# A change to a kernel

A Trainium2 kernel in raw Bass. Each change is traced through the code before it is run; then its result is given, and at the end why.

## The inputs

The reference program's inputs, by name, type and shape:

~~~text
x: float32 [3125, 32]
src: int32 [53125]
dst: int32 [53125]
edge_attr_10: float32 [53125, 10]
edge_attr_16: float32 [53125, 16]
edge_attr_3: float32 [53125, 3]
edge_weight: float32 [53125]
edge_weight1: float32 [53125, 1]
L0_gnn_W1m: float32 [80, 64]
L0_gnn_b1m: float32 [64]
L0_gnn_W2m: float32 [64, 32]
L0_gnn_b2m: float32 [32]
L0_gnn_W1u: float32 [64, 64]
L0_gnn_b1u: float32 [64]
L0_gnn_W2u: float32 [64, 32]
L0_gnn_b2u: float32 [32]
L1_gnn_Wl: float32 [3, 32, 256]
L1_gnn_bl: float32 [3, 256]
L1_gnn_Wr: float32 [3, 32, 256]
L1_gnn_br: float32 [3, 256]
L1_gnn_att: float32 [3, 8, 32]
L1_gnn_conv_bias: float32 [3, 32]
L1_gnn_bn_gamma: float32 [3, 32]
L1_gnn_bn_beta: float32 [3, 32]
L2_gnn_W1: float32 [10, 16]
L2_gnn_W2: float32 [16, 896]
L3_gnn_W1: float32 [3, 32, 32]
L3_gnn_bias1: float32 [32]
L3_gnn_gamma1: float32 [32]
L3_gnn_beta1: float32 [32]
L3_gnn_W2: float32 [3, 32, 32]
L3_gnn_bias2: float32 [32]
L3_gnn_gamma2: float32 [32]
L3_gnn_beta2: float32 [32]
~~~

## The kernel

This version passes the check below. Parts that the changes do not touch are left out, as marked.

~~~python
import concourse.bass as bass
from concourse import mybir
from concourse.alu_op_type import AluOpType as ALU
from contextlib import ExitStack
import itertools
import numpy as np
F32, I32, BF16, U8, F16 = mybir.dt.float32, mybir.dt.int32, mybir.dt.bfloat16, mybir.dt.uint8, mybir.dt.float16
ACT = mybir.ActivationFunctionType
AX = mybir.AxisListType
N, D, E = 3125, 32, 53125
PN, BN = 125, 25
R, J, W = 16, 1, 128
Q, G = 4, 4
C = -(-E // (R * W))
RW = C * W
EP = R * RW
T = R * J
FW = G * W
H = 8
DS = D + H
SR, ZD = EP + 128 * BN, 7
BIG = 1.0e30
# ... lines 23 to 27 left out
G1, G2 = 7, 4
NB = G1 * G2
def went(n, back=0):
    return n + 1 + CREDIT - back
def after(eng, sem, count):
    if count > 0:
        eng.wait_ge(sem, count)
class Mem:
    pass
class Step:
    def __init__(self, nc, name):
        self.nc, self.name, self.stack, self.semaphores = nc, name, ExitStack(), []
# ... lines 40 to 48 left out
    def sb(self, name, shape, dt=F32):
        return self.stack.enter_context(self.nc.sbuf_tensor(f"{self.name}_{name}", shape, dt))
    def ps(self, name, shape, dt=F32):
        return self.stack.enter_context(self.nc.psum_tensor(f"{self.name}_ps_{name}", shape, dt))
# ... lines 53 to 58 left out
def allocate(nc, ctx, a):
    m = Mem()
    def sb(name, shape, dt):
        return ctx.enter_context(nc.sbuf_tensor(name, shape, dt))
    m.ident = sb("ident", [128, 128], F32)
    m.keep = sb("keep", [128, G, RW], U8)
# ... lines 65 to 67 left out
    m.last = sb("last_edge", [128, BN], I32)
# ... lines 69 to 75 left out
    m.rows = sb("last_rows", [128, BN, D], F32)
    m.ones = sb("ones_over_n", [PN, PN], F32)
    m.table = nc.dram_tensor("node_table", [N, D], F32).ap()
    m.starts = nc.dram_tensor("starts_dram", [SR, DS], F32).ap()
    m.wide = nc.dram_tensor("node_wide_table", [N, DS], F32).ap()
# ... lines 81 to 84 left out
    m.grp_n = nc.dram_tensor("group_natural", [C, Q, FW], F16).ap()
    m.plc_n = nc.dram_tensor("place_natural", [C, Q, FW], BF16).ap()
    m.ew_n = nc.dram_tensor("weight_natural", [C, Q, FW], F32).ap()
    m.groups = sb("pick_groups", [PN, G1], F32)
    m.place = sb("pick_place", [128, 1], F32)
    m.stack = sb("pick_stack", [128, D], F32)
    m.a = a
    return m
def link(eng, sem, count, ins):
    count[0] += 1
    ins.then_inc(sem, 1)
    eng.wait_ge(sem, count[0])
def graph_step(nc, m):
    a = m.a
    with Step(nc, "graph") as st:
        sb = st.sb
# ... lines 101 to 131 left out
        groups = [list(range(b, min(b + 4, BN))) for b in range(0, BN, 4)]
# ... lines 133 to 174 left out
            def step(ins):
                link(dve, s["chain"], n, ins)
# ... lines 177 to 263 left out
def links_step(nc, m):
    BLOCKS = [(b, min(128, C * T - b)) for b in range(0, C * T, 128)]
    with Step(nc, "links") as st:
        sb = st.sb
        s = st.sems("chain", "ordered", "turned", "copied", "stored")
        src, hi, grp = sb("src", [128, C * T]), sb("hi", [128, C * T]), sb("grp", [128, C * T])
# ... lines 270 to 276 left out
            def step(ins):
                link(dve, s["chain"], n, ins)
# ... lines 279 to 308 left out
        def _(sp):
            for v, to in enumerate((m.ew_n, m.grp_n, m.plc_n)):
                rows = to.rearrange("c q (g w) -> (c q g) w", w=W)
# ... lines 312 to 315 left out
def norm_step(nc, m, name):
    with Step(nc, name) as st:
# ... lines 318 to 325 left out
            def step(ins):
                link(dve, s["chain"], n, ins)
# ... lines 328 to 340 left out
        @block.scalar
# ... lines 342 to 347 stand in the diff
        border = st.sb("border", [R, DS])
# ... lines 349 to 353 left out
        def _(sp):
            sp.dma_start(m.table.rearrange("(p b) f -> p (b f)", b=BN), m.h[:, :]).then_inc(s["table_stored"], 16)
# ... lines 356 to 374 left out
def collect_step(nc, m, name, sums, rows, to=None):
# ... lines 376 to 407 left out
        last = dve.tensor_tensor_scan(to[:, g, :], m.keep[:, g, c * W:(c + 1) * W], new[:, g, :], before[:, g, W - 1:W],
                                      ALU.mult, ALU.add)
# ... lines 410 to 412 left out
        eng.sem_inc(s[n], CREDIT)
# ... lines 414 to 425 stand in the diff
        xs = [sb(f"xs{k}", [128, G, W]) for k in range(2)]
        xd = [sb(f"xd{k}", [128, G, W]) for k in range(2)]
        hid = [sb(f"hid{k}", [128, 2, FW]) for k in range(2)]
        msg = [sb(f"msg{k}", [128, G, W]) for k in range(2)]
        sc = [sb(f"sc{k}", [128, G, W]) for k in range(2)]
        ob = [sb(f"ob{k}", [128, R * D]) for k in range(2)]
        w1s, w1d = sb("w1s", [128, 2, 128]), sb("w1d", [128, 2, 128])
        w1e = sb("w1e", [Q * 16, 2, 128])
# ... lines 434 to 439 stand in the diff
        ps_m = ps("m", [128, FW])
        ps_s = ps("s", [128, G, 128])
        block = st.block()
        n_w = 4 * Q + 2 + Q
        @block.sync
        def _(sp):
            def load(c):
                k = c % DEEP
                after(sp, s["dst_turned"], c - DEEP + 1)
                sp.dma_start(starts[k][:, :, :], m.starts_chunks[c]).then_inc(s[f"starts_loaded{k}"], 16)
# ... lines 450 to 455 stand in the diff
                p, rr = q // 2, q % 2
# ... lines 457 to 461 left out
            for rr in range(2):
# ... lines 463 to 473 stand in the diff
        def _(pool):
            pool.memset(w1s[:, :, :], 0.0)
# ... lines 476 to 487 stand in the diff
            for t in range(C + 2):
                if t < C:
                    act.wait_ge(s["src_turned"], t + 1)
                    after(act, s["u_made"], t - 1)
                    act.activation(xs[t % 2][:, :, :], ps_xs[:, :, :], ACT.Copy).then_inc(s["src_copied"], 1)
# ... lines 493 to 499 left out
                if 0 <= t - 2 < C:
# ... lines 501 to 505 left out
                    act.wait_ge(s["sums_turned"], c + 1)
                    after(act, s[f"sums_stored{c % 2}"], 16 * (c // 2))
# ... lines 508 to 520 stand in the diff
                for g in range(G):
                    last = pe.transpose(ps_xd[:, g, :], starts[k][:, g * Q:(g + 1) * Q, :].rearrange("p q f -> p (q f)"), m.ident[:, :])
                last.then_inc(s["dst_turned"], 1)
            def hidden(c):
                k = c % DEEP
                pe.wait_ge(s["src_copied"], c + 1)
# ... lines 527 to 539 left out
            def sums(c):
                pe.wait_ge(s["msg_scanned"], c + 1)
                after(pe, s["sums_copied"], c)
# ... lines 543 to 559 stand in the diff
            for t in range(C + 2):
# ... lines 561 to 565 left out
                if 0 <= t - 2 < C:
                    c = t - 2
                    dve.wait_ge(s["msg_ready"], c + 1)
# ... lines 569 to 574 stand in the diff
    with Step(nc, "mp_update") as st:
        sb = st.sb
        ps = st.ps
        s = st.sems("w_loaded", "joined", "transposed", "copied", "hidden_made", "hidden_ready", "out_made", "added", "bias_added")
# ... lines 579 to 587 left out
        ps_o = ps("ps_o", [PN, 2, 512])
        groups = [list(range(g, min(g + GB, BN))) for g in range(0, BN, GB)]
# ... lines 590 to 669 left out
          .then_inc(s["stat_out"], 1)
# ... lines 671 to 677 stand in the diff
    g.keep_pen = st.sb("keep_pen", [128, RW], BF16)
# ... lines 679 to 687 left out
    g.rep = st.sb("rep", [3 * Q * H, 2, Q, 128], BF16)
    g.logits = st.sb("logits", [128, RW])
    g.top = st.sb("top", [128, RW + 1])
    g.lse = st.sb("lse", [128, RW])
    g.h_t = st.sb("h_t", [D, BN, PN])
    g.rows = st.sb("rows", [128, BN, DS])
# ... lines 694 to 697 left out
def gat_prepare_step(nc, m, g):
    with Step(nc, "gat_prepare") as st:
# ... lines 700 to 714 left out
            def step(ins):
                link(dve, s["chain"], n, ins)
# ... lines 717 to 744 left out
        def _(pe):
            pe.wait_ge(s["head_ready"], 1)
            pe.transpose(ps_h[:, :], g.of_head[:, :], m.ident[:, :]).then_inc(s["head_t_made"], 1)
            pe.wait_ge(s["flags_ready"], 1)
            pe.matmul(ps_f[:, :, :], g.of_head[:, :], flags[:, :, :], start=True, stop=True).then_inc(s["flags_small"], 1)
# ... lines 750 to 765 stand in the diff
# ... lines 766 to 768 left out
        own = sb("own", [128, W])
        high = sb("high", [128, W])
        prev = sb("prev", [128, W])
# ... lines 772 to 780 stand in the diff
# ... lines 781 to 783 left out
# ... lines 784 to 800 stand in the diff
        def _(sp):
            def load(c):
                k = c % DEEP
# ... lines 804 to 817 stand in the diff
            sp.dma_start(att[:, :], a.att[layer].rearrange("h o -> (h o)").partition_broadcast(128)).then_inc(s["w_loaded"], 16)
            for half in range(2):
                sp.dma_start(attc[:, half:half + 1], a.att[layer].rearrange("(t h) o -> t (h o)", t=2)[half].unsqueeze(1),
# ... lines 821 to 825 left out
            for v, b in enumerate((a.bl[layer].rearrange("(h o) -> h o", h=H), a.br[layer].rearrange("(h o) -> h o", h=H), a.att[layer])):
# ... lines 827 to 852 stand in the diff
                act.wait_ge(s["src_turned"], c + 1)
                after(act, s[f"values_stored{c % DEEP}"], 16 * (c // DEEP))
                after(act, s["logits_made"], c - DEEP + 1)
                act.activation(xs[c % DEEP][:, :, :], ps_xs[:, :, :], ACT.Copy).then_inc(s["src_copied"], 1)
# ... lines 857 to 863 left out
            def raise_(c):
                act.wait_ge(s["args_ready"], c + 1)
                after(act, s["summed"], c - 1)
                act.activation(exps[c % 2][:, :, :], args[c % 2][:, :, :], ACT.Exp).then_inc(s["exps_made"], 1)
# ... lines 868 to 878 left out
        def _(pe):
            def take_in(c):
# ... lines 881 to 883 left out
# ... lines 884 to 912 stand in the diff
# ... lines 913 to 917 left out
                for q in range(Q):
                    pe.matmul(ps_u[q][:, :, :], wr[32 * q:32 * q + 32, 128 * half:128 * half + 128],
                              xd[c % 2][32 * q:32 * q + 32, :, :], start=False, stop=True).then_inc(s["u_made"], 1)
# ... lines 921 to 927 stand in the diff
                    pe.matmul(ps_l[32 * j:32 * j + 32, 0:W], lin_d[:, :], xd[c % 2][:, j, :], start=False, stop=False)
                for t in range(2 * Q):
                    pe.wait_ge(s["u_bent"], 2 * Q * c + t + 1)
                    for j in range(G):
# ... lines 932 to 986 stand in the diff
# ... lines 987 to 989 left out
            dve.wait_ge(s["w_loaded"], 16 * n_w)
# ... lines 991 to 1013 left out
            def soften(c):
                cs = slice(c * W, (c + 1) * W)
# ... lines 1016 to 1022 stand in the diff
                step(dve.tensor_tensor(prev[:, :], g.top[:, cs], g.keep_pen[:, cs], ALU.add))
                step(dve.tensor_tensor(prev[:, :], prev[:, :], own[:, :], ALU.max))
                after(dve, s["exps_made"], c - 1)
                dve.tensor_tensor(args[c % 2][:, 0, :], prev[:, :], g.top[:, now], ALU.subtract)
                dve.tensor_tensor(args[c % 2][:, 1, :], g.logits[:, cs], g.top[:, now], ALU.subtract).then_inc(s["args_ready"], 1)
            def add_up(c):
                cs = slice(c * W, (c + 1) * W)
                ex = exps[c % 2]
                dve.wait_ge(s["exps_made"], c + 1)
                step(dve.tensor_tensor(kept[:, :], ex[:, 0, :], g.keep[:, cs], ALU.mult))
                step(dve.tensor_tensor(begun[:, :], ex[:, 0, :], kept[:, :], ALU.subtract))
                step(dve.tensor_tensor(begun[:, :], begun[:, :], ex[:, 1, :], ALU.add))
                step(dve.tensor_tensor_scan(g.lse[:, cs], kept[:, :], begun[:, :], 0.0 if c == 0 else g.lse[:, c * W - 1:c * W],
# ... lines 1036 to 1050 stand in the diff
            add_up(C - 1)
def gat_softmax_step(nc, m, g, layer):
    with Step(nc, f"gat_softmax{layer}") as st:
        sb, ps = st.sb, st.ps
# ... lines 1055 to 1092 left out
        def _(dve):
            n = [0]
            def step(ins):
                link(dve, s["chain"], n, ins)
# ... lines 1097 to 1144 left out
            step(dve.scalar_tensor_tensor(g.lse[:, :], g.head_pen[:, :], carry[:, 1:2], g.lse[:, :], ALU.add, ALU.max))
def gat_messages_step(nc, m, g, layer):
    a = m.a
# ... lines 1148 to 1154 stand in the diff
                    "first_made", "rest_made", "second_made", "third_made", "parts_moved0", "parts_moved1", "y_made", "y_copied",
                    "spread", "spread_copied", "own_turned", "own_copied", "weighted", "weighted_pool", "heads_added", "scanned", "sums_turned", "sums_copied",
                    "sums_stored0", "sums_stored1")
        xs = [sb(f"values{k}", [128, G, W]) for k in range(DEEP)]
        parts = [sb(f"parts{k}", [128, 3, PW], BF16) for k in range(2)]
        al = [sb(f"spread{k}", [3 * Q * H, G, PW], BF16) for k in range(2)]
        y = [sb(f"y{t}", [128, FW]) for t in range(2 * Q)]
        wx = [sb(f"weighted{t}", [128, FW]) for t in range(2 * Q)]
        sc = [sb(f"sc{k}", [128, G, W]) for k in range(2)]
# ... lines 1164 to 1175 stand in the diff
            return t in (2, 6)
        def by_vector(c, t):
# ... lines 1178 to 1185 stand in the diff
                    eng.wait_ge(s["weighted_pool"], by_pool(c, t))
                else:
                    eng.wait_ge(s["weighted"], by_vector(c, t))
# ... lines 1189 to 1195 left out
        def _(sp):
# ... lines 1197 to 1200 left out
            def move(p):
                k, w = p % 2, columns(p)
                if p >= 2:
                    sp.wait_ge(s["spread"], (PIECES[p - 2][0] + PIECES[p - 2][1]) * NT)
# ... lines 1205 to 1216 left out
            for c in range(C):
# ... lines 1218 to 1220 left out
                if c >= 1:
                    sp.wait_ge(s["sums_copied"], c)
                    sp.dma_start(g.sums_chunks[c - 1], ob[(c - 1) % 2][:, :, :].rearrange("p r f -> p (r f)")).then_inc(s[f"sums_stored{(c - 1) % 2}"], 16)
                if c + DEEP < C:
                    load(c + DEEP)
            sp.wait_ge(s["sums_copied"], C)
            sp.dma_start(g.sums_chunks[C - 1], ob[(C - 1) % 2][:, :, :].rearrange("p r f -> p (r f)")).then_inc(s[f"sums_stored{(C - 1) % 2}"], 16)
# ... lines 1228 to 1230 left out
        def _(pe):
            def project(c, half):
                if half == 0:
                    pe.wait_ge(s[f"values_loaded{c % DEEP}"], 16 * (c // DEEP + 1))
                for q in range(Q):
# ... lines 1236 to 1266 stand in the diff
                for q in range(Q):
                    t = half * Q + q
                    wait_weighted(pe, c, t)
                    last = pe.matmul(ps_m[32 * q:32 * q + 32, :, :], g.mean[:, :], wx[t][:, :], start=(half == 0), stop=(half == 1))
# ... lines 1271 to 1280 stand in the diff
            for c in range(C):
# ... lines 1282 to 1299 left out
        def _(dve):
            def shifted(p):
                w = columns(p)
                dve.tensor_tensor(weights(p), weights(p), g.lse[:, PIECES[p][0] * W:PIECES[p][0] * W + w], ALU.subtract).then_inc(s["shifted"], 1)
            def rest(p):
                k, w = p % 2, columns(p)
                dve.wait_ge(s["first_made"], p + 1)
                dve.tensor_tensor(weights(p), weights(p), parts[k][:, 0, 0:w], ALU.subtract).then_inc(s["rest_made"], 1)
            def third(p):
                k, w = p % 2, columns(p)
# ... lines 1310 to 1319 stand in the diff
                after(dve, s["scanned"], c)
                scan_groups(dve, m, sc[c % 2], ps_m, sc[1 - c % 2], c).then_inc(s["scanned"], 1)
            for p in range(2):
                shifted(p)
            dve.memset(sc[1][:, :, :], 0.0).then_inc(s["state_zeroed"], 1)
# ... lines 1325 to 1343 left out
        def _(act):
            def raise_(p):
# ... lines 1346 to 1350 left out
                act.activation(parts[k][:, 0, 0:w], weights(p), ACT.Copy).then_inc(s["first_made"], 1)
            def second(p):
                k, w = p % 2, columns(p)
                act.wait_ge(s["rest_made"], p + 1)
                act.activation(parts[k][:, 1, 0:w], weights(p), ACT.Copy).then_inc(s["second_made"], 1)
            def take_y(c, t):
                act.wait_ge(s["y_made"], c * NT + t + 1)
# ... lines 1358 to 1374 stand in the diff
                second(p)
# ... lines 1376 to 1402 left out
def gat_self_step(nc, m, g, layer):
    a = m.a
    GB = 4
    groups = [list(range(b, min(b + GB, BN))) for b in range(0, BN, GB)]
    with Step(nc, f"gat_self{layer}") as st:
        sb, ps = st.sb, st.ps
# ... lines 1409 to 1416 left out
        ps_u = ps("u", [128, 4, 512])
        ps_l = ps("l", [PN, BN, H])
# ... lines 1419 to 1488 left out
def gat_norm_step(nc, m, g, layer):
    a = m.a
    with Step(nc, f"gat_norm{layer}") as st:
        sb = st.sb
        s = st.sems("w_loaded", "v_made", "v_used", "own_shifted", "own_made", *bn_sems())
# ... lines 1494 to 1497 left out
        weighted = sb("weighted", [PN, 2, 2, H * D])
# ... lines 1499 to 1513 left out
            def step(ins):
                link(dve, s["chain"], n, ins)
# ... lines 1516 to 1583 left out
        last = dve.tensor_tensor_scan(to[:, g, :], m.keep[:, g, bass.ds(c * W, W)], new[:, g, :], before[:, g, W - 1:W],
                                      ALU.mult, ALU.add)
# ... lines 1586 to 1595 left out
        last = pe.transpose(ps_s[:, j, :], sc[k][:, j, :], m.ident[:, :])
# ... lines 1597 to 1607 left out
UP = 112
# ... lines 1609 to 1623 left out
        sb, ps = st.sb, st.ps
# ... lines 1625 to 1692 left out
            def step(ins):
                link(dve, s["chain"], n, ins)
# ... lines 1695 to 1713 left out
    DEEP = 4
    with Step(nc, "equi_edges") as st:
        sb, ps = st.sb, st.ps
        s = st.sems("ids_copied", "src_rows0", "src_rows1", "starts_loaded0", "starts_loaded1", "dst_turned", "x_scanned", "pool_turn", *tail_sems(), "state_zeroed", "x_back", "a_copied", "x_left", "projected", "a_ready",
                    "a_transposed", "at_copied", "pad_zeroed", "g_made", "g_weighed", "g_halved", "g_added", "acted", "spread", "ftr_ready", "chain")
        rows = [sb(f"rows{k}", [128, R, D]) for k in range(2)]
# ... lines 1720 to 1724 left out
        at = [sb(f"inputs_t{k}", [UP, Q, 128]) for k in range(2)]
        prod = [sb(f"prod{k}", [128, K2 * OUT2]) for k in range(DEEP)]
# ... lines 1727 to 1731 left out
        sc = [sb(f"sc{k}", [128, G, W]) for k in range(2)]
        ob = [sb(f"ob{k}", [128, R * D]) for k in range(2)]
# ... lines 1734 to 1737 left out
        ps_s = ps("s", [128, G, 128])
# ... lines 1739 to 2018 left out
        sb, ps = st.sb, st.ps
# ... lines 2020 to 2023 left out
        rows = [sb(f"rows{k}", [128, R, D]) for k in range(2)]
        wrows = [sb(f"wrows{k}", [128, R, D]) for k in range(2)]
        grp = [sb(f"grp{k}", [PN, Q, FW], F16) for k in range(2)]
        plc = [sb(f"plc{k}", [128, Q, FW], BF16) for k in range(2)]
        wts = [sb(f"wts{k}", [128, FW]) for k in range(2)]
        mask = [sb(f"mask{b}", [PN, Q, FW], BF16) for b in range(G1)]
        prod = [sb(f"prod{q}", [128, FW]) for q in range(Q)]
        msg = sb("msg", [128, G, W])
        sc = [sb(f"sc{k}", [128, G, W]) for k in range(2)]
        ob = [sb(f"ob{k}", [128, R * D]) for k in range(2)]
        rest = sb("rest", [PN, BN * D])
        ps_p = ps("p", [128, Q, FW])
        ps_r = ps("r", [128, G, W])
        ps_g = ps("g", [128, G, W])
        ps_s = [ps(f"s{k}", [128, G, 128]) for k in range(2)]
# ... lines 2039 to 2084 left out
            link(dve, s["part_made"], n, dve.tensor_copy(parts[0], x))
            link(dve, s["part_made"], n, dve.tensor_tensor(rest3, x, parts[0], ALU.subtract))
            link(dve, s["part_made"], n, dve.tensor_copy(parts[1], rest3))
            dve.tensor_tensor(parts[2], rest3, parts[1], ALU.subtract).then_inc(s["table_made"], 1)
# ... lines 2089 to 2099 left out
            def select(i, q):
                if q == 0:
                    dve.wait_ge(s[f"places_loaded{i % 2}"], 16 * (i // 2 + 1))
                    after(dve, s["reduced"], i)
                dve.wait_ge(s["picked"], i * Q + q + 1)
                dve.scalar_tensor_tensor(prod[q][:, :], plc[i % 2][:, q, :], m.place[:, 0:1], ps_p[:, q, :],
                                         ALU.is_equal, ALU.mult).then_inc(s["selected"], 1)
# ... lines 2107 to 2147 left out
            def pick(i, b):
                pe.wait_ge(s["mask_made"], i * G1 + b + 1)
                for q in range(Q):
                    if b == 0:
                        after(pe, s["selected"], (i - 1) * Q + q + 1)
                    for v in range(3):
                        last = pe.matmul(ps_p[:, q, :], table[:, v, b * 128:(b + 1) * 128], mask[b][:, q, :],
                                         start=(b == 0 and v == 0), stop=(b == G1 - 1 and v == 2))
                    if b == G1 - 1:
                        last.then_inc(s["picked"], 1)
                if b < G1 - 1:
                    last.then_inc(s["mask_used"], 1)
# ... lines 2160 to 2197 left out
        sb, ps = st.sb, st.ps
        s = st.sems("w_loaded", "transposed", "copied", "mixed", *bn_sems())
# ... lines 2200 to 2206 left out
        ps_o = ps("o", [PN, 2, 512])
        groups = [list(range(t, min(t + 4, BN))) for t in range(0, BN, 4)]
# ... lines 2209 to 2235 left out
            def step(ins):
                link(dve, s["chain"], n, ins)
# ... lines 2238 to 2259 left out
        table = st.sb("pick_table", [PN, 3, NB * D], BF16)
# ... lines 2261 to 2334 left out
~~~

## The check

Each version is built for the chip and then run in the instruction-level simulator with its race detector on. The run must end, and the outputs must be finite and agree with the reference within bounds. A version can fail by a data race, a semaphore race, a deadlock, NaN or inf, wrong values, a read of memory that it has not written, or a refusal by the build. The simulator fills memory that was never written with NaN and refuses most reads of bytes that still belong to an earlier tile.

## Change 1, to the kernel above

~~~diff
--- before.py
+++ after.py
@@ -342,6 +342,7 @@
         def _(act):
             act.wait_ge(s["var_ready"], 1)
             act.activation(var[:, :], var[:, :], ACT.Sqrt).then_inc(s["std_ready"], 1)
+PERIOD = 4
 def publish_step(nc, m, name):
     with Step(nc, name) as st:
         s = st.sems("rows_ready", "table_stored", "rows_scattered", "border_rows", "border_stored")
@@ -414,12 +415,16 @@
 def mp_edges_step(nc, m):
     a = m.a
     DEEP = 3
+    gathered = [c for c in range(C) if c % PERIOD]
+    PICKS = Q * len(range(0, C, PERIOD))
+    LEAD = Q
     with Step(nc, "mp_edges") as st:
         sb, ps = st.sb, st.ps
         s = st.sems("w_zeroed", "w_loaded", "state_zeroed", *[f"src_rows{k}" for k in range(DEEP)],
                     *[f"starts_loaded{k}" for k in range(DEEP)], *[f"ef_loaded{k}" for k in range(DEEP)],
                     "src_turned", "dst_turned", "src_copied", "dst_scanned", "u_made", "hidden_ready", "msg_made", "msg_ready",
-                    "msg_scanned", "sums_turned", "sums_copied", "sums_stored0", "sums_stored1")
+                    "msg_scanned", "sums_turned", "sums_copied", "sums_stored0", "sums_stored1", "part_made", "table_made",
+                    "groups_loaded0", "groups_loaded1", "places_loaded0", "places_loaded1", "mask_made", "picked", "selected")
         rows = [sb(f"rows{k}", [128, R, D]) for k in range(DEEP)]
         starts = [sb(f"starts{k}", [128, R, D]) for k in range(DEEP)]
         ef = [sb(f"ef{k}", [Q * 16, G, W]) for k in range(DEEP)]
@@ -434,6 +439,13 @@
         w2 = sb("w2m", [128, 2, 128])
         b1 = sb("b1m", [128, 1])
         b2 = sb("b2m", [128, 1])
+        table = sb("table", [PN, 3, NB * D], BF16)
+        grp = [sb(f"grp{k}", [PN, FW], F16) for k in range(2)]
+        plc = [sb(f"plc{k}", [128, FW], BF16) for k in range(2)]
+        mask = [[sb(f"mask{k}_{b}", [PN, FW], BF16) for b in range(G1)] for k in range(2)]
+        prod = sb("prod", [128, Q, FW])
+        rest = sb("rest", [PN, BN * D])
+        ps_p = [ps(f"p{k}", [128, FW]) for k in range(2)]
         ps_xs = ps("xs", [128, G, W])
         ps_xd = ps("xd", [128, G, W])
         ps_u = ps("u", [128, 2, FW])
@@ -450,6 +462,14 @@
                 after(sp, s["u_made"], c - DEEP + 1)
                 for g in range(G):
                     sp.dma_start(ef[k][:, g, :], a.ef_t[Q * 16 * g:Q * 16 * (g + 1), c * W:(c + 1) * W]).then_inc(s[f"ef_loaded{k}"], 16)
+            def load_links(n):
+                c, q, k = PERIOD * (n // Q), n % Q, n % 2
+                after(sp, s["mask_made"], (n - 1) * G1)
+                sp.dma_start(grp[k][:, :], m.grp_n[c, q, :].partition_broadcast(PN)).then_inc(s[f"groups_loaded{k}"], 16)
+                after(sp, s["selected"], n - 1)
+                sp.dma_start(plc[k][:, :], m.plc_n[c, q, :].partition_broadcast(128)).then_inc(s[f"places_loaded{k}"], 16)
+            for n in range(2):
+                load_links(n)
             load(0)
             sp.wait_ge(s["w_zeroed"], 1)
             for q in range(Q):
@@ -463,11 +483,15 @@
                 sp.dma_start(b1[64 * rr:64 * rr + 64, :], a.b1m.unsqueeze(1), allow_slow_non_contiguous=True).then_inc(s["w_loaded"], 16)
             load(1)
             load(2)
+            for n in range(2, LEAD + 2):
+                load_links(n)
             for c in range(C):
                 sp.wait_ge(s["sums_copied"], c + 1)
                 sp.dma_start(m.sums_chunks[c], ob[c % 2][:, :]).then_inc(s[f"sums_stored{c % 2}"], 16)
                 if c + DEEP < C:
                     load(c + DEEP)
+                if c + LEAD + 2 < PICKS:
+                    load_links(c + LEAD + 2)
             for k in range(2):
                 sp.wait_ge(s[f"sums_stored{k}"], 16 * HALF)
         @block.gpsimd
@@ -476,12 +500,13 @@
             pool.memset(w1d[:, :, :], 0.0)
             pool.memset(w1e[:, :, :], 0.0)
             pool.memset(w2[:, :, :], 0.0).then_inc(s["w_zeroed"], 1)
-            for c in range(C):
-                after(pool, s["src_turned"], c - DEEP + 1)
+            for x, c in enumerate(gathered):
+                if x >= DEEP:
+                    pool.wait_ge(s["src_turned"], gathered[x - DEEP] + 1)
                 for r in range(R):
-                    pool.indirect_dma_start(rows[c % DEEP][:, r, :], None, m.table,
+                    pool.indirect_dma_start(rows[x % DEEP][:, r, :], None, m.table,
                                             bass.IndirectOffsetOnAxis(ap=m.src[:, c * T + r:c * T + r + 1], axis=0))\
-                        .then_inc(s[f"src_rows{c % DEEP}"], 16)
+                        .then_inc(s[f"src_rows{x % DEEP}"], 16)
         @block.scalar
         def _(act):
             act.wait_ge(s["w_loaded"], 16 * n_w)
@@ -508,13 +533,30 @@
                     act.activation(ob[c % 2][:, :], ps_s[:, :, :].rearrange("p g n -> p (g n)"), ACT.Copy).then_inc(s["sums_copied"], 1)
         @block.tensor
         def _(pe):
-            pe.wait_ge(s["w_loaded"], 16 * n_w)
+            def pick(n, groups):
+                for b in groups:
+                    pe.wait_ge(s["mask_made"], n * G1 + b + 1)
+                    if b == 0:
+                        after(pe, s["selected"], n - 1)
+                    for v in range(3):
+                        last = pe.matmul(ps_p[n % 2][:, :], table[:, v, b * 128:(b + 1) * 128], mask[n % 2][b][:, :],
+                                         start=(b == 0 and v == 0), stop=(b == G1 - 1 and v == 2))
+                    if b == G1 - 1:
+                        last.then_inc(s["picked"], 1)
             def take_in(c):
                 k = c % DEEP
-                pe.wait_ge(s[f"src_rows{k}"], 16 * T * (c // DEEP + 1))
-                after(pe, s["src_copied"], c)
-                for g in range(G):
-                    last = pe.transpose(ps_xs[:, g, :], rows[k][:, g * Q:(g + 1) * Q, :].rearrange("p q f -> p (q f)"), m.ident[:, :])
+                if c % PERIOD == 0:
+                    pe.wait_ge(s["selected"], Q * (c // PERIOD + 1))
+                    after(pe, s["src_copied"], c)
+                    for q in range(Q):
+                        last = pe.matmul(ps_xs[32 * q:32 * q + 32, :, :], m.stack[:, :], prod[:, q, :], start=True, stop=True)
+                else:
+                    x = gathered.index(c)
+                    pe.wait_ge(s[f"src_rows{x % DEEP}"], 16 * T * (x // DEEP + 1))
+                    after(pe, s["src_copied"], c)
+                    for g in range(G):
+                        last = pe.transpose(ps_xs[:, g, :], rows[x % DEEP][:, g * Q:(g + 1) * Q, :].rearrange("p q f -> p (q f)"),
+                                            m.ident[:, :])
                 last.then_inc(s["src_turned"], 1)
                 pe.wait_ge(s[f"starts_loaded{k}"], 16 * (c // DEEP + 1))
                 after(pe, s["dst_scanned"], c)
@@ -543,17 +585,50 @@
                 for g in range(G):
                     last = pe.transpose(ps_s[:, g, :], sc[c % 2][:, g, :], m.ident[:, :])
                 last.then_inc(s["sums_turned"], 1)
+            pe.wait_ge(s["table_made"], 1)
+            for n in range(LEAD):
+                pick(n, range(G1))
+            pe.wait_ge(s["w_loaded"], 16 * n_w)
             for t in range(C + 2):
                 if 0 <= t - 2 < C:
                     messages(t - 2)
+                if t + LEAD < PICKS:
+                    pick(t + LEAD, range(0, 4))
                 if t < C:
                     take_in(t)
                 if 0 <= t - 1 < C:
                     hidden(t - 1)
+                if t + LEAD < PICKS:
+                    pick(t + LEAD, range(4, G1))
                 if 0 <= t - 2 < C:
                     sums(t - 2)
         @block.vector
         def _(dve):
+            n = [0]
+            parts = [table[:, v, 0:BN * D] for v in range(3)]
+            def make_masks(i):
+                dve.wait_ge(s[f"groups_loaded{i % 2}"], 16 * (i // 2 + 1))
+                after(dve, s["picked"], i - 1)
+                for b in range(G1):
+                    dve.tensor_scalar(mask[i % 2][b][:, :], grp[i % 2][:, :], m.groups[:, b:b + 1], None, ALU.is_equal)\
+                       .then_inc(s["mask_made"], 1)
+            def select(i):
+                q, k = i % Q, i % 2
+                dve.wait_ge(s[f"places_loaded{k}"], 16 * (i // 2 + 1))
+                if i >= Q:
+                    dve.wait_ge(s["src_turned"], PERIOD * (i // Q - 1) + 1)
+                dve.wait_ge(s["picked"], i + 1)
+                dve.scalar_tensor_tensor(prod[:, q, :], plc[k][:, :], m.place[:, 0:1], ps_p[k][:, :],
+                                         ALU.is_equal, ALU.mult).then_inc(s["selected"], 1)
+            dve.memset(table[:, :, BN * D:], 0.0)
+            link(dve, s["part_made"], n, dve.tensor_copy(parts[0], m.h[:, :]))
+            link(dve, s["part_made"], n, dve.tensor_tensor(rest[:, :], m.h[:, :], parts[0], ALU.subtract))
+            link(dve, s["part_made"], n, dve.tensor_copy(parts[1], rest[:, :]))
+            dve.tensor_tensor(parts[2], rest[:, :], parts[1], ALU.subtract).then_inc(s["table_made"], 1)
+            make_masks(0)
+            for i in range(Q):
+                make_masks(i + 1)
+                select(i)
             dve.memset(xd[1][:, :, :], 0.0).then_inc(s["state_zeroed"], 1)
             dve.memset(sc[1][:, :, :], 0.0).then_inc(s["state_zeroed"], 1)
             dve.wait_ge(s["state_zeroed"], 2)
@@ -569,6 +644,10 @@
                     after(dve, s["sums_turned"], c - 1)
                     after(dve, s["msg_scanned"], c)
                     scan_groups(dve, m, sc[c % 2], msg[c % 2], sc[1 - c % 2], c).then_inc(s["msg_scanned"], 1)
+                if t + LEAD + 1 < PICKS:
+                    make_masks(t + LEAD + 1)
+                if t + LEAD < PICKS:
+                    select(t + LEAD)
 def mp_update_step(nc, m):
     a = m.a
     GB = 4
@@ -671,7 +750,6 @@
 def bn_act(act, s, b):
     act.wait_ge(s["bn_var"], 1)
     act.activation(b["rstd"][:, :], b["rstd"][:, :], ACT.Sqrt).then_inc(s["bn_std"], 1)
-PERIOD = 4
 def gat_memory(nc, st, m):
     g = Mem()
     g.keep = st.sb("keep", [128, RW], U8)
@@ -750,16 +828,12 @@
 def gat_scores_step(nc, m, g, layer):
     a = m.a
     DEEP = 3
-    gathered = [c for c in range(C) if c % PERIOD]
-    PICKS = Q * len(range(0, C, PERIOD))
-    LEAD = Q + 1
     with Step(nc, f"gat_scores{layer}") as st:
         sb, ps = st.sb, st.ps
         s = st.sems("w_loaded", "chain", "w_made", "lb_made", "lb_taken", "state_zeroed", *[f"src_rows{k}" for k in range(DEEP)],
                     *[f"starts_loaded{k}" for k in range(DEEP)], *[f"values_stored{k}" for k in range(DEEP)],
                     "src_turned", "dst_turned", "own_turned", "src_copied", "dst_scanned", "u_made", "u_bent", "logits_made",
-                    "logits_taken", "args_ready", "exps_made", "summed", "table_made", "groups_loaded0", "groups_loaded1", "places_loaded0",
-                    "places_loaded1", "mask_made", "mask_used", "picked", "selected")
+                    "logits_taken", "args_ready", "exps_made", "summed")
         rows = [sb(f"rows{k}", [128, R, D]) for k in range(DEEP)]
         starts = [sb(f"starts{k}", [128, R, D]) for k in range(DEEP)]
         begin = [sb(f"begin{k}", [128, R, H]) for k in range(DEEP)]
@@ -772,9 +846,10 @@
         args = [sb(f"args{k}", [128, 2, W]) for k in range(2)]
         exps = [sb(f"exps{k}", [128, 2, W]) for k in range(2)]
         kept = sb("kept", [128, W])
-        begun = high
+        begun = sb("begun", [128, W])
         wl, wr = sb("wl", [128, H * D]), sb("wr", [128, H * D])
-        att, folded = (exps[k][:, :, :].rearrange("p x w -> p (x w)") for k in range(2))
+        att = sb("att", [128, H * D])
+        folded = sb("folded", [128, H * D])
         lin_s, lin_d = sb("lin_s", [128, Q * H]), sb("lin_d", [128, Q * H])
         lin = sb("lin", [128, H])
         attc = sb("attc", [128, 2])
@@ -784,17 +859,11 @@
         bh = sb("bh", [H, 3, D])
         bh1 = sb("bh1", [H, 1])
         lb = sb("lb", [128, 1])
-        table = sb("table", [PN, 3, NB * D], BF16)
-        grp = [sb(f"grp{k}", [PN, FW], F16) for k in range(2)]
-        plc = [sb(f"plc{k}", [128, FW], BF16) for k in range(2)]
-        mask = [sb(f"mask{b}", [PN, FW], BF16) for b in range(G1)]
-        prod = sb("prod", [128, Q, FW])
-        rest = prod[0:PN, 0:2, :].rearrange("p q e -> p (q e)")[:, 0:BN * D]
         ps_u = [ps(f"u{q}", [128, G, W]) for q in range(Q)]
         ps_xs = ps("xs", [128, G, W])
         ps_xd = ps("xd", [128, G, W])
         ps_l = ps("l", [128, FW])
-        ps_p = ps("p", [128, FW])
+        ps_o = ps("own", [128, FW])
         n_w = 2 * Q + 1 + 4 + 2 + 3
         block = st.block()
         @block.sync
@@ -804,14 +873,6 @@
                 after(sp, s["own_turned"], c - DEEP + 1)
                 sp.dma_start(starts[k][:, :, :], m.starts_chunks[c]).then_inc(s[f"starts_loaded{k}"], 16)
                 sp.dma_start(begin[k][:, :, :], m.own_chunks[c]).then_inc(s[f"starts_loaded{k}"], 16)
-            def load_links(n):
-                c, q, k = PERIOD * (n // Q), n % Q, n % 2
-                after(sp, s["mask_made"], (n - 1) * G1)
-                sp.dma_start(grp[k][:, :], m.grp_n[c, q, :].partition_broadcast(PN)).then_inc(s[f"groups_loaded{k}"], 16)
-                after(sp, s["selected"], n - 1)
-                sp.dma_start(plc[k][:, :], m.plc_n[c, q, :].partition_broadcast(128)).then_inc(s[f"places_loaded{k}"], 16)
-            for n in range(2):
-                load_links(n)
             for w, to in ((a.Wl, wl), (a.Wr, wr)):
                 for q in range(Q):
                     sp.dma_start(to[32 * q:32 * q + 32, :], w[layer]).then_inc(s["w_loaded"], 16)
@@ -827,26 +888,21 @@
                 sp.dma_start(bh[:, v, :], b).then_inc(s["w_loaded"], 16)
             for c in range(DEEP):
                 load(c)
-            for n in range(2, LEAD + 1):
-                load_links(n)
             for c in range(C):
                 sp.wait_ge(s["src_copied"], c + 1)
                 sp.dma_start(g.values[c], xs[c % DEEP][:, :, :].rearrange("p g w -> p (g w)")).then_inc(s[f"values_stored{c % DEEP}"], 16)
                 if c + DEEP < C:
                     load(c + DEEP)
-                if c + LEAD + 1 < PICKS:
-                    load_links(c + LEAD + 1)
             for k in range(DEEP):
                 sp.wait_ge(s[f"values_stored{k}"], 16 * len(range(k, C, DEEP)))
         @block.gpsimd
         def _(pool):
-            for x, c in enumerate(gathered):
-                if x >= DEEP:
-                    pool.wait_ge(s["src_turned"], gathered[x - DEEP] + 1)
+            for c in range(C):
+                after(pool, s["src_turned"], c - DEEP + 1)
                 for r in range(R):
-                    pool.indirect_dma_start(rows[x % DEEP][:, r, :], None, m.table,
+                    pool.indirect_dma_start(rows[c % DEEP][:, r, :], None, m.table,
                                             bass.IndirectOffsetOnAxis(ap=m.src[:, c * T + r:c * T + r + 1], axis=0))\
-                        .then_inc(s[f"src_rows{x % DEEP}"], 16)
+                        .then_inc(s[f"src_rows{c % DEEP}"], 16)
         @block.scalar
         def _(act):
             def copy_sources(c):
@@ -884,29 +940,11 @@
                 for j in range(G):
                     last = pe.transpose(ps_xd[:, j, :], starts[k][:, j * Q:(j + 1) * Q, :].rearrange("p q f -> p (q f)"), m.ident[:, :])
                 last.then_inc(s["dst_turned"], 1)
-                if c % PERIOD == 0:
-                    pe.wait_ge(s["selected"], Q * (c // PERIOD + 1))
-                    after(pe, s["src_copied"], c)
-                    for q in range(Q):
-                        last = pe.matmul(ps_xs[32 * q:32 * q + 32, :, :], m.stack[:, :], prod[:, q, :], start=True, stop=True)
-                else:
-                    x = gathered.index(c)
-                    pe.wait_ge(s[f"src_rows{x % DEEP}"], 16 * T * (x // DEEP + 1))
-                    after(pe, s["src_copied"], c)
-                    for j in range(G):
-                        last = pe.transpose(ps_xs[:, j, :], rows[x % DEEP][:, j * Q:(j + 1) * Q, :].rearrange("p q f -> p (q f)"),
-                                            m.ident[:, :])
+                pe.wait_ge(s[f"src_rows{k}"], 16 * T * (c // DEEP + 1))
+                after(pe, s["src_copied"], c)
+                for j in range(G):
+                    last = pe.transpose(ps_xs[:, j, :], rows[k][:, j * Q:(j + 1) * Q, :].rearrange("p q f -> p (q f)"), m.ident[:, :])
                 last.then_inc(s["src_turned"], 1)
-            def pick(n, groups):
-                bank = ps_u[n][:, :, :] if n < Q else ps_p[:, :]
-                for b in groups:
-                    pe.wait_ge(s["mask_made"], n * G1 + b + 1)
-                    if b == 0 and n > Q:
-                        pe.wait_ge(s["selected"], n)
-                    for v in range(3):
-                        last = pe.matmul(bank, table[:, v, b * 128:(b + 1) * 128], mask[b][:, :],
-                                         start=(b == 0 and v == 0), stop=(b == G1 - 1 and v == 2))
-                    last.then_inc(s["picked" if b == G1 - 1 else "mask_used"], 1)
             def project(c, half):
                 if half == 0:
                     pe.wait_ge(s["src_copied"], c + 1)
@@ -921,7 +959,7 @@
             def logits(c):
                 pe.wait_ge(s["lb_taken"], 1)
                 after(pe, s["logits_taken"], c)
-                pe.transpose(ps_l[:, W:2 * W], begin[c % DEEP][:, :, :].rearrange("p r h -> p (r h)"), m.ident[:, :]).then_inc(s["own_turned"], 1)
+                pe.transpose(ps_o[:, 0:W], begin[c % DEEP][:, :, :].rearrange("p r h -> p (r h)"), m.ident[:, :]).then_inc(s["own_turned"], 1)
                 for j in range(G):
                     pe.matmul(ps_l[32 * j:32 * j + 32, 0:W], lin_s[:, :], xs[c % DEEP][:, j, :], start=True, stop=False)
                 for j in range(G):
@@ -932,55 +970,20 @@
                         last = pe.matmul(ps_l[32 * j:32 * j + 32, 0:W], wa[:, t, :], bent[t][:, j, :],
                                          start=False, stop=(t == 2 * Q - 1))
                 last.then_inc(s["logits_made"], 1)
-            pe.wait_ge(s["table_made"], 1)
-            for n in range(LEAD):
-                pick(n, range(G1))
             pe.wait_ge(s["w_made"], 1)
             pe.matmul(ps_l[:, W:W + 1], g.of_head_t[:, :], bh1[:, :], start=True, stop=True).then_inc(s["lb_made"], 1)
             take_in(0)
             for c in range(C):
                 project(c, 0)
-                if c + LEAD < PICKS:
-                    pick(c + LEAD, range(0, 4))
                 if c + 1 < C:
                     take_in(c + 1)
                 project(c, 1)
-                if c + LEAD < PICKS:
-                    pick(c + LEAD, range(4, G1))
                 logits(c)
         @block.vector
         def _(dve):
             n = [0]
             def step(ins):
                 link(dve, s["chain"], n, ins)
-            def make_masks(i):
-                dve.wait_ge(s[f"groups_loaded{i % 2}"], 16 * (i // 2 + 1))
-                for b in range(G1):
-                    if b < G1 - 1:
-                        after(dve, s["mask_used"], (i - 1) * (G1 - 1) + b + 1)
-                    else:
-                        after(dve, s["picked"], i)
-                    dve.tensor_scalar(mask[b][:, :], grp[i % 2][:, :], m.groups[:, b:b + 1], None, ALU.is_equal)\
-                       .then_inc(s["mask_made"], 1)
-            def select(i):
-                q, k = i % Q, i % 2
-                dve.wait_ge(s[f"places_loaded{k}"], 16 * (i // 2 + 1))
-                if i >= Q:
-                    dve.wait_ge(s["src_turned"], PERIOD * (i // Q - 1) + 1)
-                dve.wait_ge(s["picked"], i + 1)
-                dve.scalar_tensor_tensor(prod[:, q, :], plc[k][:, :], m.place[:, 0:1],
-                                         ps_u[q][:, :, :].rearrange("p g w -> p (g w)") if i < Q else ps_p[:, :],
-                                         ALU.is_equal, ALU.mult).then_inc(s["selected"], 1)
-            parts = [table[:, v, 0:BN * D] for v in range(3)]
-            dve.memset(table[:, :, BN * D:], 0.0)
-            step(dve.tensor_copy(parts[0], m.h[:, :]))
-            step(dve.tensor_tensor(rest[:, :], m.h[:, :], parts[0], ALU.subtract))
-            step(dve.tensor_copy(parts[1], rest[:, :]))
-            dve.tensor_tensor(parts[2], rest[:, :], parts[1], ALU.subtract).then_inc(s["table_made"], 1)
-            make_masks(0)
-            for i in range(Q):
-                make_masks(i + 1)
-                select(i)
             dve.memset(xd[1][:, :, :], 0.0).then_inc(s["state_zeroed"], 1)
             dve.memset(g.top[:, 0:1], -BIG).then_inc(s["state_zeroed"], 1)
             dve.memset(lin_s[:, :], 0.0)
@@ -1016,7 +1019,7 @@
                 now = slice(c * W + 1, (c + 1) * W + 1)
                 dve.wait_ge(s["logits_made"], c + 1)
                 dve.tensor_scalar(g.logits[:, cs], ps_l[:, 0:W], lb[:, 0:1], None, ALU.add)
-                step(dve.scalar_tensor_tensor(own[:, :], g.keep[:, cs], -BIG, ps_l[:, W:2 * W], ALU.mult, ALU.add))
+                step(dve.scalar_tensor_tensor(own[:, :], g.keep[:, cs], -BIG, ps_o[:, 0:W], ALU.mult, ALU.add))
                 dve.sem_inc(s["logits_taken"], 1)
                 step(dve.tensor_tensor(high[:, :], g.logits[:, cs], own[:, :], ALU.max))
                 step(dve.tensor_tensor_scan(g.top[:, now], g.keep_pen[:, cs], high[:, :], g.top[:, c * W:c * W + 1], ALU.add, ALU.max))
@@ -1036,15 +1039,9 @@
                                             ALU.mult, ALU.add))
                 dve.sem_inc(s["summed"], 1)
             scan_targets(0)
-            select(LEAD - 1)
-            make_masks(LEAD)
             for c in range(C):
                 if c + 1 < C:
                     scan_targets(c + 1)
-                if c + LEAD < PICKS:
-                    select(c + LEAD)
-                if c + LEAD + 1 < PICKS:
-                    make_masks(c + LEAD + 1)
                 soften(c)
                 if c >= 1:
                     add_up(c - 1)
@@ -1148,7 +1145,6 @@
     DEEP = 3
     PIECES = ((0, 2), (2, 6), (8, 6), (14, 6), (20, 6))
     PW = 6 * W
-    RING = 3
     with Step(nc, f"gat_messages{layer}") as st:
         sb, ps = st.sb, st.ps
         s = st.sems("w_loaded", "state_zeroed", *[f"values_loaded{k}" for k in range(DEEP)], "shifted", "alpha_made",
@@ -1164,12 +1160,12 @@
         ob = [sb(f"ob{k}", [128, R, DS]) for k in range(2)]
         wl = sb("wl", [128, H * D])
         ps_y = [ps(f"y{q}", [128, FW]) for q in range(Q)]
-        ps_a = [ps(f"a{k}", [128, FW]) for k in range(RING)]
+        ps_a = [ps(f"a{k}", [128, FW]) for k in range(2)]
         ps_m = ps("m", [128, G, W])
+        ps_s = ps("s", [128, G, 128])
         NT = 2 * Q
         NP = 2
         NV = NT - NP
-        ITEMS = NT + 2
         wide = [sb(f"wide{k}", [128, FW]) for k in range(NP)]
         block = st.block()
         def on_pool(t):
@@ -1178,8 +1174,6 @@
             return c * NV + t + 1 - (t >= 2) - (t >= 6)
         def by_pool(c, t):
             return c * NP + (t >= 2) + (t >= 6)
-        def slot(c, x):
-            return ps_a[(c * ITEMS + x - (c > 0)) % RING]
         def wait_weighted(eng, c, t):
             if c >= 0:
                 if on_pool(t):
@@ -1236,31 +1230,28 @@
                     after(pe, s["y_copied"], (2 * c + half - 1) * Q + q + 1)
                     pe.matmul(ps_y[q][:, :], wl[32 * q:32 * q + 32, 128 * half:128 * half + 128],
                               xs[c % DEEP][32 * q:32 * q + 32, :, :], start=True, stop=True).then_inc(s["y_made"], 1)
-            def free_slot(c, x):
-                n = c * ITEMS + x - (c > 0) - RING
-                if n < 0:
-                    return
-                c0 = (n + 1) // ITEMS
-                x0 = n - c0 * ITEMS + (c0 > 0)
-                if x0 == NT:
-                    pe.wait_ge(s["own_copied"], c0 + 1)
-                elif x0 == NT + 1:
-                    pe.wait_ge(s["sums_copied"], c0)
-                elif on_pool(x0):
-                    pe.wait_ge(s["spread_copied"], by_pool(c0, x0))
-                else:
-                    pe.wait_ge(s["weighted"], by_vector(c0, x0))
             def spread(c, t):
+                n = c * (NT + 1) + t
                 p = piece_of(c)
                 at = (c - PIECES[p][0]) * W
                 if t == 0:
                     pe.wait_ge(s[f"parts_moved{p % 2}"], 16 * 3 * G * (p // 2 + 1))
-                free_slot(c, t)
-                pe.matmul(slot(c, t)[:, :], g.rep[:, t // Q, t % Q, :], al[p % 2][:, :, at:at + W], start=True, stop=True)\
+                free_slot(n)
+                pe.matmul(ps_a[n % 2][:, :], g.rep[:, t // Q, t % Q, :], al[p % 2][:, :, at:at + W], start=True, stop=True)\
                   .then_inc(s["spread"], 1)
+            def free_slot(n):
+                if n >= 2:
+                    c, t = (n - 2) // (NT + 1), (n - 2) % (NT + 1)
+                    if t < NT and on_pool(t):
+                        pe.wait_ge(s["spread_copied"], by_pool(c, t))
+                    elif t < NT:
+                        pe.wait_ge(s["weighted"], by_vector(c, t))
+                    else:
+                        pe.wait_ge(s["own_copied"], c + 1)
             def own(c):
-                free_slot(c, NT)
-                pe.transpose(slot(c, NT)[:, 0:128], g.lse[:, c * W:(c + 1) * W], m.ident[:, :]).then_inc(s["own_turned"], 1)
+                n = c * (NT + 1) + NT
+                free_slot(n)
+                pe.transpose(ps_a[n % 2][:, 0:128], g.lse[:, c * W:(c + 1) * W], m.ident[:, :]).then_inc(s["own_turned"], 1)
             def add_heads(c, half):
                 if half == 0:
                     after(pe, s["scanned"], c)
@@ -1271,10 +1262,9 @@
                 last.then_inc(s["heads_added"], 1)
             def sums(c):
                 pe.wait_ge(s["scanned"], c + 1)
-                free_slot(c + 1, NT + 1 if c + 1 < C else 0)
-                to = slot(c + 1, NT + 1 if c + 1 < C else 0)
+                after(pe, s["sums_copied"], c)
                 for j in range(G):
-                    last = pe.transpose(to[:, j * 128:(j + 1) * 128], sc[c % 2][:, j, :], m.ident[:, :])
+                    last = pe.transpose(ps_s[:, j, :], sc[c % 2][:, j, :], m.ident[:, :])
                 last.then_inc(s["sums_turned"], 1)
             pe.wait_ge(s["w_loaded"], 16 * Q)
             project(0, 0)
@@ -1310,10 +1300,11 @@
                 dve.wait_ge(s["second_made"], p + 1)
                 dve.tensor_tensor(parts[k][:, 2, 0:w], weights(p), parts[k][:, 1, 0:w], ALU.subtract).then_inc(s["third_made"], 1)
             def weigh(c, t):
+                n = c * (NT + 1) + t
                 dve.wait_ge(s["spread"], c * NT + t + 1)
                 dve.wait_ge(s["y_copied"], c * NT + t + 1)
                 after(dve, s["heads_added"], 2 * (c - 1) + t // Q + 1)
-                dve.tensor_tensor(wx[t][:, :], slot(c, t)[:, :], y[t][:, :], ALU.mult).then_inc(s["weighted"], 1)
+                dve.tensor_tensor(wx[t][:, :], ps_a[n % 2][:, :], y[t][:, :], ALU.mult).then_inc(s["weighted"], 1)
             def scan(c):
                 dve.wait_ge(s["heads_added"], 2 * c + 2)
                 after(dve, s["sums_turned"], c - 1)
@@ -1358,17 +1349,19 @@
                 wait_weighted(act, c - 1, t)
                 act.activation(y[t][:, :], ps_y[t % Q][:, :], ACT.Copy).then_inc(s["y_copied"], 1)
             def take_spread(c, t):
+                n = c * (NT + 1) + t
                 act.wait_ge(s["spread"], c * NT + t + 1)
                 after(act, s["weighted_pool"], by_pool(c, t) - NP)
-                act.activation(wide[(t >= 6)][:, :], slot(c, t)[:, :], ACT.Copy).then_inc(s["spread_copied"], 1)
+                act.activation(wide[(t >= 6)][:, :], ps_a[n % 2][:, :], ACT.Copy).then_inc(s["spread_copied"], 1)
             def take_own(c):
+                n = c * (NT + 1) + NT
                 act.wait_ge(s["own_turned"], c + 1)
                 after(act, s[f"sums_stored{c % 2}"], 16 * (c // 2))
-                act.activation(ob[c % 2][:, :, D:DS], slot(c, NT)[:, 0:128].rearrange("p (r h) -> p r h", h=H), ACT.Copy)\
+                act.activation(ob[c % 2][:, :, D:DS], ps_a[n % 2][:, 0:128].rearrange("p (r h) -> p r h", h=H), ACT.Copy)\
                    .then_inc(s["own_copied"], 1)
             def take_sums(c):
                 act.wait_ge(s["sums_turned"], c + 1)
-                act.activation(ob[c % 2][:, :, 0:D], slot(c + 1, NT + 1 if c + 1 < C else 0)[:, :].rearrange("p (r f) -> p r f", f=D), ACT.Copy)\
+                act.activation(ob[c % 2][:, :, 0:D], ps_s[:, :, :].rearrange("p g (q f) -> p (g q) f", f=D), ACT.Copy)\
                    .then_inc(s["sums_copied"], 1)
             for p in range(2):
                 raise_(p)
~~~

### Trace

1. The diff in order.
   - `PERIOD = 4` moves up, ahead of `publish_step`.
   - `mp_edges_step` head: `gathered`, `PICKS`, `LEAD`, and nine semaphores (`part_made` through `selected`).
   - New SBUF `table`, `grp`, `plc`, `mask`, `prod`, `rest`; new PSUM `ps_p` (two banks).
   - SP: `load_links` twice at the start, then `range(2, LEAD + 2)`, then inside the store loop.
   - Pool: gathers only for `gathered`, slots `x % DEEP`.
   - PE: `pick`, a new `take_in`, picks inside the loop.
   - DVE: table split, `make_masks`, `select`, and a tail inside the loop.
   - `gat_scores_step`: picks removed, plain gathers restored, `begun`, `att`, `folded` get their own memory, `ps_o` replaces `ps_p`.
   - `gat_messages_step`: the ring of three becomes `ps_a` of two plus `ps_s`.

2. Constants. C = ceil(53125/2048) = 26. Chunks 0, 4, ..., 24 are picked, seven of them, so `PICKS` = 28; `LEAD` = 4. PSUM in `mp_edges`: `ps_p` 2, `ps_xs` 1, `ps_xd` 1, `ps_u` 2, `ps_m` 1, `ps_s` 1, which is 8 banks, the number the Trainium skill's PSUM page gives. `gat_scores`: 4+1+1+1+1 = 8. `gat_messages`: 4+2+1+1 = 8. All fit.

3. Start-up of the picks: can it block? SP issues links 0 and 1 with no waits. Link 2 waits `mask_made` 7 and `selected` 1, link 3 waits 14 and 2, link 4 waits 21 and 3, link 5 waits 28 and 4. DVE runs masks 0, masks 1, select 0, masks 2, select 1, masks 3, select 2, masks 4, select 3. Masks 2 need link 2's group load, whose wait of 7 is met by masks 0. Masks 3 need link 3, which needs `mask_made` 14 and, from the preceding place load, `selected` 1; both come earlier. Masks 4 need link 4's groups, after link 3's place load (`selected` 2). PE runs picks 0 to 3; pick 3 waits `selected` 2. Nothing circular: the prologue ends with `mask_made` 35, `selected` 4, and links 0 to 5 issued.

4. Buffer reuse in the picks. `after(dve, s["picked"], i - 1)` frees `mask[i % 2]` from pick i-2. `after(pe, s["selected"], n - 1)` frees `ps_p[n % 2]` from select n-2. `grp[k]` is refilled after `(n - 1) * G1` masks, which covers link n-2. `plc[k]` is refilled after `selected` n-1, likewise. `prod[:, q, :]` is rewritten after `src_turned` reaches `PERIOD * (i // Q - 1) + 1`; for i = 4 that is 1, the chunk 0 matmul. These accesses are ordered.

5. Steady supply of links: is each one loaded before the trip that needs it? DVE trip t ends with `make_masks(t + LEAD + 1)`, link t+5, then `select(t + 4)`.
   - t = 0: link 5, loaded in the prologue. Select 4 needs pick 4 from PE trip 0 (halves on either side of `take_in(0)`). `take_in(0)` needs `selected` 4, already reached. Select 4 needs `src_turned` 1, given by that `take_in`. Trip 0 goes through.
   - t = 1: `make_masks(6)` waits `groups_loaded0` at 16 * (6 // 2 + 1) = 64, that is, links 0, 2, 4 and 6.
   Who issues link 6? The prologue range is 2..5. In the loop, `load_links(c + LEAD + 2)` with c = 0 gives 6, but the trip begins with `sp.wait_ge(s["sums_copied"], c + 1)`, so `sums_copied` must be 1.

6. What brings `sums_copied` to 1? ACT does it inside `if 0 <= t - 2 < C:`, after `act.wait_ge(s["sums_turned"], c + 1)` with c = 0. `sums_turned` comes from PE `sums(0)`, run in PE trip t = 2, which begins `pe.wait_ge(s["msg_scanned"], c + 1)`, a value of 1. `msg_scanned` is raised by DVE `scan_groups(...)` under `c = t - 2`, so for chunk 0 in DVE trip t = 2. That follows the tail of DVE trip 1 in program order.

7. Is the circle real? DVE trip 1 waits for link 6; link 6 on SP waits for `sums_copied` 1; that waits for ACT's chunk 0 copy; that waits for PE `sums(0)`; that waits for DVE's scan in trip 2. The Trainium skill's PSUM page states the VectorE queue is strict FIFO, so the scan cannot overtake the blocked mask op. Could another instruction raise `groups_loaded0`? Only `load_links` raises it, and only SP calls that. Could `after` drop the wait? It is a plain `dve.wait_ge`, and the SP wait has c + 1 = 1. Could `t + LEAD + 1 < PICKS` skip it? 6 < 28, so it runs. Lines 561 to 565 are left out, but they precede the chunk 0 test of the same trip and cannot move a `t - 2` scan to trip 1. The circle closes on every schedule.

8. `gat_scores`: `begun` no longer shares `high`, and `att`, `folded` no longer share `exps`, which removes aliases. `ps_o` is written by the transpose and read by `own`; `logits_taken` guards it as it does `ps_l`. Closed by `after(pe, s["logits_taken"], c)`.

9. `gat_messages`: nine items per chunk over two slots. For n = 9, t = 0 of chunk 1, `free_slot` looks at n-2 = 7: chunk 0, t = 7, `by_vector(0, 7)` = 6, the sixth vector weighing. For n = 10 it looks at 8, so `own_copied` 1. `sums` is guarded by `after(pe, s["sums_copied"], c)` on its own `ps_s`. The numbers agree.

10. Weighing. Who fills `m.groups`, `m.place` and the natural link tables before this step, and the call order, stand in lines left out; the verdict does not need them. Step 7 is certain on every schedule and strikes in the second trip of the edge loop, before any output of the step. The forecast is that DVE, SP, ACT and PE wait on one another for ever.

Verdict before the run: it deadlocks (chance of passing: 3 in 100).

### Result

The version deadlocked.

~~~text
DeadlockException: Deadlock detected!
simulate(): machine quiescent with 5 timeline(s) still parked — deadlock:
  Core 0: SP waits for ACT, ACT waits for PE, PE waits for DVE, DVE waits for SP.
  The program has branches, so an instruction said to be still to come may never run.
  Core 0: SP is stuck at I-701 (DMACopy, kernel.py:490): mp_edges_sums_copied (Sem122) is 0 and must be >= 1. ACT I-1956 (Activation, kernel.py:533) would add 1, but comes 5 instructions after I-1948, where ACT is stuck; 25 more instructions would add to it.
  Core 0: ACT is stuck at I-1948 (EventSemaphore, just before kernel.py:517): mp_edges_src_turned (Sem112) is 2 and must be >= 3. PE I-2502 (Matmult, kernel.py:558) would add 1, but comes 17 instructions after I-2481, where PE is stuck; 23 more instructions would add to it.
  Core 0: PE is stuck at I-2481 (EventSemaphore, just before kernel.py:542): mp_edges_mask_made (Sem131) is 42 and must be >= 43. DVE I-4005 (TensorScalarPtr, kernel.py:613) would add 1, but comes 1 instruction after I-4004, where DVE is stuck; 153 more instructions would add to it.
  Core 0: DVE is stuck at I-4004 (EventSemaphore, just before kernel.py:613): mp_edges_groups_loaded0 (Sem127) is 48 and must be >= 64. SP I-710 (DMACopy, kernel.py:468) would add 16, but comes 6 instructions after I-701, where SP is stuck; 10 more instructions would add to it.
  ... the rest is left out
~~~

## Trying a fix

Steps 5 to 7 found this. SP I-701 waits for `sums_copied` 1 while DVE I-4004 needs `groups_loaded0` 64 but has 48: link 6 lies behind that wait. The repair can issue every link one trip earlier, in the prologue and the loop alike.

~~~diff
--- before.py
+++ after.py
@@ -484,5 +484,5 @@
             load(1)
             load(2)
-            for n in range(2, LEAD + 2):
+            for n in range(2, LEAD + 3):
                 load_links(n)
             for c in range(C):
@@ -491,6 +491,6 @@
                 if c + DEEP < C:
                     load(c + DEEP)
-                if c + LEAD + 2 < PICKS:
-                    load_links(c + LEAD + 2)
+                if c + LEAD + 3 < PICKS:
+                    load_links(c + LEAD + 3)
             for k in range(2):
                 sp.wait_ge(s[f"sums_stored{k}"], 16 * HALF)
~~~

Link 6 now waits for `mask_made` 35 and `selected` 5, both reached by DVE trip 0. Store trip c issues link c + 7, which DVE trip c + 2 needs after its scan; its waits are met by trip c + 1. Links 0 to 27 are each issued once, and no memory is added. The remaining risk is a hidden fault: the order in which `m.groups`, `m.place` and `m.stack` are filled is not printed. Chance of passing: 87 in 100.

The patched version passed the check.

The pass confirms that the cycle is gone and that no second fault shows in this check; the patched version was not run on a chip. The patch cures the fault, adds no wait and gives up nothing of the change. "every link one trip earlier" is too wide: links 2 to 5 keep their place, and only those from 6 on move. Issuing link c + 6 at the head of store trip c, ahead of the `sums_copied` wait, would be only another way to write the patch: SP would issue the same instructions in the same order.

## Why change 1 failed

The rule comes from the code: a queue stops at its wait, and each instruction that would still raise one of these semaphores stands behind one of the four waits. The Trainium skill's PSUM page calls VectorE's queue strict FIFO, so a chip would hang too (not run).

Before the change, `gat_scores_step` also loaded link c + 6 in trip c of SP's loop, but behind `src_copied`. For chunk 0 what that count needs from DVE, the selects of picks 0 to 3 among it, comes before DVE waits for link 6, so no circle closed there.

The trace in hindsight. Steps 5 to 7 decided it, and they hold. Step 7 traces the circle through `sums(0)`; PE and ACT parked earlier in their queues, but the dependence that step 7 names holds as well. The result settles step 10's forecast, including the trip. Steps 8 and 9 (`gat_scores`, `gat_messages`) are supported by the patched version's pass, in the simulator only. Step 7 touched left-out lines, without resting on them.

To carry over. When prefetches move into a loop whose trip begins with a wait on a late pipeline stage, compare the first item issued behind that wait with the trip in which the consumer, on an in-order queue, first needs it before producing that stage's input.
